# Last-chunk PSUM placement and tile hand-off at the tail, with prologue reordering across the scalar, vector and Pool engines

A Trainium2 kernel in raw Bass, reviewed for correctness before it was run.

## The reference

~~~python
import numpy as np
import jax
import jax.numpy as jnp
def _softmax(x, axis=-1):
    return jax.nn.softmax(x, axis=axis)
def _gelu(x):
    return jax.nn.gelu(x, approximate=True)
def _silu(x):
    return jax.nn.silu(x)
def _sigmoid(x):
    return jax.nn.sigmoid(x)
def _layernorm(x, axis=-1, eps=1e-05):
    m = jnp.mean(x, axis=axis, keepdims=True)
    v = jnp.var(x, axis=axis, keepdims=True)
    return (x - m) / jnp.sqrt(v + eps)
def _scatter_add(tgt, idx, src, axis=0):
    return tgt.at[idx].add(src)
def _segment_sum(src, seg, n):
    return jax.ops.segment_sum(src, seg, n)
kernel_name = 'mk_seq_postln_d1_jaxref_r4_cb6094'
def setup_inputs(seed: int=0):
    np.random.seed(seed)
    _w = jnp.asarray
    def _L0_attn_setup():
        import jax, jax.numpy as jnp
        import numpy as np
        B, T, D = (4, 1024, 256)
        def _rmsnorm(y, w):
            return y * jax.lax.rsqrt(jnp.mean(y * y, axis=-1, keepdims=True) + 1e-06) * w
        key = jax.random.key(seed)
        ks = jax.random.split(key, 6)
        std = np.sqrt(2.0 / D).astype(np.float32)
        return {'x': jax.random.normal(ks[0], (B, T, D), dtype=jnp.float32), 'Wr': jax.random.normal(ks[1], (D, D), dtype=jnp.float32) * std, 'Wk': jax.random.normal(ks[2], (D, D), dtype=jnp.float32) * std, 'Wv': jax.random.normal(ks[3], (D, D), dtype=jnp.float32) * std, 'Wo': jax.random.normal(ks[4], (D, D), dtype=jnp.float32) * std, 'decay': jnp.ones((D,), dtype=jnp.float32) * 0.99, 'ln_w': jnp.ones((D,), dtype=jnp.float32)}
    _L0_attn_in = _L0_attn_setup()
    def _L0_ffn_setup():
        import jax, jax.numpy as jnp
        import numpy as np
        def _binarize(w):
            alpha = jax.lax.stop_gradient(jnp.mean(jnp.abs(w), axis=1, keepdims=True))
            bw = alpha * jnp.sign(w)
            return w + jax.lax.stop_gradient(bw - w)
        key = jax.random.key(seed)
        k1, k2, k3, k4, k5 = jax.random.split(key, 5)
        D, H = (256, 1024)
        x = jax.random.normal(k1, (64, 196, D), dtype=jnp.float32)
        w1 = jax.random.normal(k2, (H, D), dtype=jnp.float32) * 0.02
        b1 = jax.random.normal(k3, (H,), dtype=jnp.float32) * 0.02
        w2 = jax.random.normal(k4, (D, H), dtype=jnp.float32) * 0.02
        b2 = jax.random.normal(k5, (D,), dtype=jnp.float32) * 0.02
        return {'x': x, 'w1': w1, 'b1': b1, 'w2': w2, 'b2': b2}
    _L0_ffn_in = _L0_ffn_setup()
    _d = {'L0_attn_x': _L0_attn_in['x'], 'L0_attn_Wr': _L0_attn_in['Wr'], 'L0_attn_Wk': _L0_attn_in['Wk'], 'L0_attn_Wv': _L0_attn_in['Wv'], 'L0_attn_Wo': _L0_attn_in['Wo'], 'L0_attn_decay': _L0_attn_in['decay'], 'L0_attn_ln_w': _L0_attn_in['ln_w'], 'L0_ffn_w1': _L0_ffn_in['w1'], 'L0_ffn_b1': _L0_ffn_in['b1'], 'L0_ffn_w2': _L0_ffn_in['w2'], 'L0_ffn_b2': _L0_ffn_in['b2']}
    _x0 = _d['L0_attn_x']
    _d['L0_attn_x'] = jax.random.normal(jax.random.fold_in(jax.random.key(seed), 1), (8, 2048, 256), dtype=_x0.dtype)
    del _x0
    return _d
def reference(L0_attn_x, L0_attn_Wr, L0_attn_Wk, L0_attn_Wv, L0_attn_Wo, L0_attn_decay, L0_attn_ln_w, L0_ffn_w1, L0_ffn_b1, L0_ffn_w2, L0_ffn_b2):
    def _L0_attn_ref(x, Wr, Wk, Wv, Wo, decay, ln_w):
        import jax, jax.numpy as jnp
        import numpy as np
        B, T, D = (4, 1024, 256)
        def _rmsnorm(y, w):
            return y * jax.lax.rsqrt(jnp.mean(y * y, axis=-1, keepdims=True) + 1e-06) * w
        Bsz, Tlen, Dm = x.shape
        r = jax.nn.sigmoid(jnp.einsum('btd,ed->bte', x, Wr))
        k = jnp.einsum('btd,ed->bte', x, Wk)
        v = jnp.einsum('btd,ed->bte', x, Wv)
        dec = jax.nn.sigmoid(decay)
        log_decay = jnp.log(jnp.clip(dec, 1e-07))
        t = jnp.arange(Tlen, dtype=x.dtype)[:, None]
        scale = jnp.exp(t * log_decay[None, :])
        kv = k * v
        cum = jnp.cumsum(kv / jnp.clip(scale, 1e-10)[None], axis=1)
        state = cum * scale[None]
        y = _rmsnorm(r * state, ln_w)
        return jnp.einsum('btd,ed->bte', y, Wo)
    def _L0_ffn_ref(x, w1, b1, w2, b2):
        import jax, jax.numpy as jnp
        import numpy as np
        def _binarize(w):
            alpha = jax.lax.stop_gradient(jnp.mean(jnp.abs(w), axis=1, keepdims=True))
            bw = alpha * jnp.sign(w)
            return w + jax.lax.stop_gradient(bw - w)
        bw1 = _binarize(w1)
        h = jnp.einsum('bsd,hd->bsh', x, bw1) + b1
        h = jax.nn.gelu(h, approximate=False)
        bw2 = _binarize(w2)
        out = jnp.einsum('bsh,dh->bsd', h, bw2) + b2
        return out
    x = L0_attn_x
    x = _layernorm(x + _L0_attn_ref(x, L0_attn_Wr, L0_attn_Wk, L0_attn_Wv, L0_attn_Wo, L0_attn_decay, L0_attn_ln_w), axis=-1)
    x = _layernorm(x + _L0_ffn_ref(x, L0_ffn_w1, L0_ffn_b1, L0_ffn_w2, L0_ffn_b2), axis=-1)
    return x
_drawn_inputs = setup_inputs
def setup_inputs(seed=0):
    import zlib
    import numpy as np
    out = dict(_drawn_inputs(seed))
    spreads = {'L0_attn_decay': (0.9900000095367432, 0.2), 'L0_attn_ln_w': (1.0, 0.2)}
    factors = {'L0_ffn_b1': 8.0, 'L0_ffn_b2': 2.923}
    for name, (base, spread) in spreads.items():
        noise = np.random.default_rng([zlib.crc32(name.encode()), seed]).standard_normal(out[name].shape)
        drawn = base * np.exp(spread * noise) if base else spread * noise
        out[name] = jnp.asarray(drawn.astype(out[name].dtype))
    for name, factor in factors.items():
        out[name] = (out[name] * factor).astype(out[name].dtype)
    return out
~~~

## The kernel before

This version passed the check below.

Parts that the change does not touch are left out, as marked.

~~~python
import concourse.bass as bass
from concourse import mybir
from contextlib import ExitStack
P = 128
def postln_layer_kernel(nc, x, Wr, Wk, Wv, Wo, decay, ln_w, w1, b1, w2, b2, out):
    fp32, fp16, i32 = mybir.dt.float32, mybir.dt.float16, mybir.dt.int32
    ALU, ACT, AX = mybir.AluOpType, mybir.ActivationFunctionType, mybir.AxisListType
    RMAX = bass.bass_isa.ReduceOp.max
    B, T, D = x.shape
    H = w1.shape[0]
    CH = 512
    CPB = T // CH
    NCH = B * CPB
    TT = CH // P
    DC = D // P
    HC = H // P
    TOP = 16384.0
    X1S = 2048.0
    YTOP = 32768.0
    HTOP = 32768.0
    TINY_ROOT = 1e-15
    TINY = 1e-30
    EPS_RMS, EPS_LN = 1e-6, 1e-5
    CLIP_SCALE, LOG_CLIP = 1e-10, 23.025850929940457
    CLIP_DEC = 1e-7
# ... lines 26 to 28 left out
    with ctx:
        def sb(name, shape, dt=fp32):
            return ctx.enter_context(nc.sbuf_tensor(name, shape, dt))
        def sem(name):
            return ctx.enter_context(nc.semaphore(name))
# ... lines 34 to 114 left out
        abs_w2 = hid[:, HC // 2:HC, :].rearrange("p (c a) t -> p c (a t)", c=DC)
        ps_o = ctx.enter_context(nc.psum_tensor("ps_o", [P, 2, CH], fp32))
        ps_f = ctx.enter_context(nc.psum_tensor("ps_f", [P, 2, CH], fp32))
        ps_r = ctx.enter_context(nc.psum_tensor("ps_r", [P, 3, CH], fp32))
        ps_s = ctx.enter_context(nc.psum_tensor("ps_s", [P, CH], fp32))
        f1_bank = [ps_f[:, 0, :], ps_f[:, 1, :], ps_r[:, 2, :]]
        NF = len(f1_bank)
        proj_bank = [ps_o[:, 0, :], ps_o[:, 1, :], ps_f[:, 0, :]]
        o_tok = ps_o[:, :, :].rearrange("p a (b d) -> p (a b) d", d=D)
        s_proj_in = [sem(f"proj_in_s{n}") for n in range(3)]
        s_wo_in, s_w1_in, s_w2_in = (sem(n) for n in ("wo_in_s", "w1_in_s", "w2_in_s"))
        s_small_in = sem("small_in_s")
        s_zeroed, s_ident, s_const = sem("zeroed_s"), sem("ident_s"), sem("const_s")
        s_wmax, s_wamax = sem("wmax_s"), sem("wamax_s")
        s_setup_pe, s_setup_ev, s_setup_v, s_setup_a = (sem(n) for n in ("setup_pe", "setup_ev", "setup_v", "setup_a"))
        s_sgn, s_wcopy, s_ready = sem("sgn_s"), sem("wcopy_s"), sem("weights_ready_s")
        s_winv, s_wscl, s_proj_hi, s_alpha, s_clip = sem("winv_s"), sem("wscl_s"), sem("proj_hi_s"), sem("alpha_s"), sem("clip_s")
        s_lnw, s_wo_hi = sem("lnw_s"), sem("wo_hi_s")
        s_passed = [sem("passed_pool_s"), sem("passed_dve_s")]
        s_x_in = [sem(f"x_in_s{n}") for n in range(CPB)]
        s_xmax, s_xscl, s_xun = sem("xmax_s"), sem("xscl_s"), sem("xun_s")
        s_xamax = sem("xamax_s")
# ... lines 137 to 153 left out
        def steps_of(eng, prologue, step):
# ... lines 155 to 158 left out
            for j in range(CPB):
                step((B - 1) * CPB + j, B - 1, j, CPB - j)
        def tile_groups(left):
            n = HC // 2 if left > 2 else 1
            return [slice(h, h + n) for h in range(0, HC, n)]
        block = ctx.enter_context(nc.Block())
        @block.sync
        def _(sp):
# ... lines 167 to 179 left out
            def step(i, b, j, left):
                if left > 4:
                    sp.wait_ge(s_u, TT * i + TT)
                    load(i + 4, b + 1, j)
                sp.wait_ge(s_zout, TT * i + TT)
                sp.dma_start(out_v[i], z_out[j % 2][:, :, :]).then_inc(s_stored[j % 2], 16)
            steps_of(sp, lambda: None, step)
            for n in range(2):
                sp.wait_ge(s_stored[n], 16 + 16 * NCH // 2)
        @block.tensor
        def _(pe):
            def transposes(dst, src, c):
                for dc in range(DC):
                    for tt in range(TT):
                        last = nc.tensor.transpose(dst[:, dc, tt * P:(tt + 1) * P],
                                                   src[:, tt, dc * P:(dc + 1) * P], ident[:, :])
                return last
            def TX(c, b, j, first=False):
                if not first:
                    pe.wait_ge(s_rk, 4 * c)
                pe.wait_ge(s_x_in[j], 16 * b + 16)
                transposes(ps_r, x_in[j], c).then_inc(s_tx, 1)
            def R(c, first, looped=True):
                pe.wait_ge(s_xh, c + 1)
                pe.wait_ge(s_xl, c + 1)
                for ec in range(DC):
                    for m in range(3):
# ... lines 207 to 210 left out
                        if m == 2 and not ec and looped:
                            pe.wait_ge(s_gelu, HC * c - 2 * HC + 6)
                        if first and not ec:
                            pe.wait_ge(s_setup_ev, m + 1)
                        n = 0
                        for w, xx in ((proj_hi, x_hi), (proj_hi, x_lo), (proj_lo, x_hi)):
                            for dc in range(DC):
                                last = nc.tensor.matmul(ps_r[:, m, :], w[:, m, dc, ec * P:(ec + 1) * P],
                                                        xx[:, dc, :], start=(n == 0), stop=(n == 3 * DC - 1))
                                n += 1
                        last.then_inc(s_proj, 1)
            def O(c, k):
                pe.wait_ge(s_ysqs, c + 1)
                if k:
                    pe.wait_ge(s_ms, c)
                if k == 1:
                    pe.wait_ge(s_alpha, HC + DC + 1)
                for tt in range(TT):
                    last = nc.tensor.matmul(ps_s[:, tt:tt + 1], y_sqs[:, tt * P:(tt + 1) * P], ones_col[:, :],
                                            start=True, stop=True)
                last.then_inc(s_sums, 1)
                pe.wait_ge(s_yh, c + 1)
                pe.wait_ge(s_yl, c + 1)
                if k == 0:
                    pe.wait_ge(s_wcopy, 2)
                if k >= 2:
                    pe.wait_ge(s_zmul, 2 * c - 2)
                elif k == 1:
                    pe.wait_ge(s_u, TT)
                for tt in range(TT):
                    n = 0
                    for dc in range(DC):
                        for yy, w in ((y_hi, wo_hi), (y_hi, wo_lo), (y_lo, wo_hi)):
                            last = nc.tensor.matmul(o_tok[:, tt, :], yy[:, dc, tt * P:(tt + 1) * P], w[:, dc, :],
                                                    start=(n == 0), stop=(n == 3 * DC - 1))
                            n += 1
                last.then_inc(s_o, 1)
            def T1(c, first):
                pe.wait_ge(s_x1, TT * c + TT)
                if not first:
                    pe.wait_ge(s_gelu, HC * c)
                transposes(ps_f, x1, c).then_inc(s_t1, 1)
            def F1(c, left):
                pe.wait_ge(s_x1h, c + 1)
                pe.wait_ge(s_x1l, c + 1)
                for hc in range(HC):
                    if hc == NF - 1:
                        pe.wait_ge(s_kv, DC * c + DC * min(left, 2))
                    if hc >= NF:
                        pe.wait_ge(s_gelu, HC * c + hc - NF + 1)
                    for dc in range(DC):
                        for n, xx in enumerate((x1_hi, x1_lo)):
                            last = nc.tensor.matmul(f1_bank[hc % NF], w1T[:, dc, hc * P:(hc + 1) * P],
                                                    xx[:, dc, :], start=(dc == 0 and n == 0),
                                                    stop=(dc == DC - 1 and n == 1))
                    last.then_inc(s_f1, 1)
            def F2(c, left):
                if left > 1:
                    pe.wait_ge(s_u, TT * c + 2 * TT)
                for tt in range(TT):
                    if tt == TT - 1 and left > 1:
                        T1(c + 1, False)
                    for hc in range(HC):
                        if tt == 0:
                            pe.wait_ge(s_hl, HC * c + hc + 1)
                        for n, hh in enumerate((hid_hi, hid_lo)):
                            last = nc.tensor.matmul(o_tok[:, tt, :], hh[:, hc, tt * P:(tt + 1) * P],
                                                    w2T[:, hc, :], start=(hc == 0 and n == 0),
                                                    stop=(hc == HC - 1 and n == 1))
                    if tt % 2:
                        last.then_inc(s_f2, 1)
            pe.wait_ge(s_ident, 2)
            TX(0, 0, 0, True)
            for n in range(3):
                pe.wait_ge(s_proj_in[n], 16)
                for dc in range(DC):
                    for ec in range(DC):
                        last = nc.tensor.transpose(proj_bank[n][:, dc * D + ec * P:dc * D + (ec + 1) * P],
                                                   proj_in[:, n, ec, dc * P:(dc + 1) * P], ident[:, :])
                last.then_inc(s_setup_pe, 1)
            def other_weights():
                pe.wait_ge(s_wo_in, 16)
                for dc in range(DC):
                    for ec in range(DC):
                        last = nc.tensor.transpose(ps_s[:, dc * D + ec * P:dc * D + (ec + 1) * P],
                                                   wo_in[:, ec, dc * P:(dc + 1) * P], ident[:, :])
                last.then_inc(s_setup_pe, 1)
                pe.wait_ge(s_sgn, 1)
                for dc in range(DC):
                    bank = ps_o[:, dc, :].bitcast(fp16)
                    for hc in range(HC):
                        last = nc.tensor.transpose(bank[:, hc * P:(hc + 1) * P],
                                                   w1_sgn[:, hc, dc * P:(dc + 1) * P], ident16[:, :])
                last.then_inc(s_setup_pe, 1)
            def w2_transposes():
                pe.wait_ge(s_sgn, 2)
                for half in range(2):
                    bank = ps_f[:, half, :].bitcast(fp16)
                    for h4 in range(HC // 2):
                        for dc in range(DC):
                            hc = half * (HC // 2) + h4
                            last = nc.tensor.transpose(bank[:, h4 * D + dc * P:h4 * D + (dc + 1) * P],
                                                       w2_sgn[:, dc, hc * P:(hc + 1) * P], ident16[:, :])
                last.then_inc(s_setup_pe, 1)
            def alpha_row():
                pe.wait_ge(s_setup_v, 3)
                pe.wait_ge(s_ms, 1)
                for dc in range(DC):
                    last = nc.tensor.matmul(ps_s[:, dc * P:(dc + 1) * P], alpha2_sq[:, dc, :], ident[:, :],
                                            start=True, stop=True)
                last.then_inc(s_setup_pe, 1)
            def prologue():
                R(0, True, looped=False)
# ... lines 324 to 327 left out
                O(0, 0)
                R(1, False, looped=False)
                pe.wait_ge(s_wcopy, 4)
                T1(0, True)
                TX(2, 0, 2)
                alpha_row()
                F1(0, NCH)
                O(1, 1)
            def step(i, b, j, left):
                if left > 2:
                    R(i + 2, False)
                F2(i, left)
                if left > 3:
                    TX(i + 3, b + (j + 3) // CPB, (j + 3) % CPB)
                if left > 1:
                    F1(i + 1, left - 1)
                if left > 2:
                    O(i + 2, 2)
            steps_of(pe, prologue, step)
        @block.scalar
        def _(act):
            def xh(c, j):
                act.wait_ge(s_tx, c + 1)
                act.wait_ge(s_xscl, c + 1)
                nc.scalar.activation(x_hi[:, :, :], ps_r[:, 0:DC, :], ACT.Copy,
                                     scale=x_scl[:, j, 0:1]).then_inc(s_xh, 1)
            def rk(c, j, ecs=range(DC)):
                act.wait_ge(s_xun, c + 1)
                for ec in ecs:
                    act.wait_ge(s_proj, 6 * c + 3 * ec + 1)
                    nc.scalar.activation(r_tanh[:, ec, :], ps_r[:, 0, :], ACT.Tanh,
                                         scale=x_scl[:, j, 2:3]).then_inc(s_rk, 1)
                    act.wait_ge(s_proj, 6 * c + 3 * ec + 2)
                    nc.scalar.activation(k_sb[:, ec, :], ps_r[:, 1, :], ACT.Copy,
                                         scale=x_scl[:, j, 3:4]).then_inc(s_rk, 1)
            def ysq(c):
                for ec in range(DC):
                    act.wait_ge(s_y, 2 * c + ec + 1)
                    nc.scalar.activation(y_sq[:, ec, :], y[:, ec, :], ACT.Square,
                                         accum_out=y_norm[:, 0, ec:ec + 1]).then_inc(s_ysq, 1)
            def yh(c):
                act.wait_ge(s_yscl, c + 1)
                nc.scalar.activation(y_hi[:, :, :], y[:, :, :], ACT.Copy, scale=y_scl[:, :]).then_inc(s_yh, 1)
            def x1h(c):
                act.wait_ge(s_t1, c + 1)
                nc.scalar.activation(x1_hi[:, :, :], ps_f[:, :, :], ACT.Copy, scale=X1S).then_inc(s_x1h, 1)
            def gelu(c, tiles=range(HC)):
                for hc in tiles:
                    act.wait_ge(s_f1, HC * c + hc + 1)
                    nc.scalar.activation(hid[:, hc, :], f1_bank[hc % NF], ACT.Gelu,
                                         bias=b1c[:, hc:hc + 1],
                                         scale=f1_scale[:, hc:hc + 1]).then_inc(s_gelu, 1)
            def hh(c, part):
                act.wait_ge(s_gelu, HC * c + part.stop)
                nc.scalar.activation(hid_hi[:, part, :], hid[:, part, :], ACT.Copy,
                                     scale=hid_scale[:, :]).then_inc(s_hh, part.stop - part.start)
            act.dma_start(lnw_c[:, :], ln_w.rearrange("(c p) -> p c", p=P),
                          allow_slow_non_contiguous=True).then_inc(s_small_in, 16)
            act.dma_start(dec_c[:, 0, :], decay.rearrange("(c p) -> p c", p=P),
                          allow_slow_non_contiguous=True).then_inc(s_small_in, 16)
            act.dma_start(b1c[:, :], b1.rearrange("(c p) -> p c", p=P),
                          allow_slow_non_contiguous=True).then_inc(s_small_in, 16)
            act.dma_start(b2r[:, :], b2.rearrange("(a d) -> a d", a=1).to_broadcast([P, D])).then_inc(s_small_in, 16)
            act.wait_ge(s_small_in, 64)
            nc.scalar.activation(dec_c[:, 1, :], dec_c[:, 0, :], ACT.Sigmoid).then_inc(s_setup_a, 1)
            xh(0, 0)
            act.wait_ge(s_setup_v, 1)
            nc.scalar.activation(dec_c[:, 2, :], dec_c[:, 1, :], ACT.Ln).then_inc(s_setup_a, 1)
            for n in range(3):
                act.wait_ge(s_setup_pe, n + 1)
                act.wait_ge(s_wscl, 1)
                nc.scalar.activation(proj_hi[:, n].rearrange("p c e -> p (c e)"), proj_bank[n], ACT.Copy,
                                     scale=w_scl[:, n:n + 1]).then_inc(s_proj_hi, 1)
            def clip_table(dc, part):
                nc.scalar.activation(clip_g[:, dc, part], steps[:, part], ACT.Exp, bias=log_clip[:, :],
                                     scale=dec_c[:, 2, dc:dc + 1]).then_inc(s_setup_a, 1)
            def wo_split_hi():
                act.wait_ge(s_setup_pe, 4)
                act.wait_ge(s_lnw, 1)
                for dc in range(DC):
                    nc.scalar.activation(wo_hi[:, dc, :], ps_s[:, dc * D:(dc + 1) * D], ACT.Copy,
                                         scale=lnw_scl[:, dc:dc + 1]).then_inc(s_wo_hi, 1)
            def alphas1():
                act.wait_ge(s_w1_in, 16)
                for hc in range(HC):
                    nc.scalar.activation(abs_w1[:, hc, :], w1_in[:, hc, :], ACT.Abs,
                                         accum_out=alpha1[:, hc:hc + 1]).then_inc(s_alpha, 1)
            def alphas2():
                act.wait_ge(s_w2_in, 16)
                for dc in range(DC):
                    nc.scalar.activation(abs_w2[:, dc, :], w2_in[:, dc, :], ACT.Abs,
                                         accum_out=alpha2[:, dc:dc + 1]).then_inc(s_alpha, 1)
            def w1_copies():
                act.wait_ge(s_setup_pe, 5)
                for dc in range(DC):
                    nc.scalar.activation(w1T[:, dc, :], ps_o[:, dc, :].bitcast(fp16), ACT.Copy).then_inc(s_wcopy, 1)
            def w2_copies():
                act.wait_ge(s_setup_pe, 6)
                for half in range(2):
                    dst = w2T[:, half * 4:half * 4 + 4, :].rearrange("p a d -> p (a d)")
                    nc.scalar.activation(dst, ps_f[:, half, :].bitcast(fp16), ACT.Copy).then_inc(s_wcopy, 1)
            def prologue():
                act.wait_ge(s_setup_a, 2)
                act.wait_ge(s_const, 1)
                for dc in range(DC):
                    clip_table(dc, slice(0, CH))
                rk(0, 0)
                xh(1, 1)
                alphas1()
                wo_split_hi()
                w1_copies()
                ysq(0)
                yh(0)
                alphas2()
                w2_copies()
                rk(1, 1, (0,))
                clip_table(0, slice(CH, T))
                rk(1, 1, (1,))
                clip_table(1, slice(CH, T))
                x1h(0)
                xh(2, 2)
                act.wait_ge(s_ready, 1)
                ysq(1)
                gelu(0, range(2))
                yh(1)
                gelu(0, range(2, HC))
                act.wait_ge(s_ready, 2)
                for part in tile_groups(NCH):
                    hh(0, part)
            def step(i, b, j, left):
                if left > 2:
                    rk(i + 2, (j + 2) % CPB)
                    ysq(i + 2)
                if left > 1:
                    x1h(i + 1)
                if left > 2:
                    yh(i + 2)
                if left > 3:
                    xh(i + 3, (j + 3) % CPB)
                if left > 3:
                    gelu(i + 1)
                    for part in tile_groups(left - 1):
                        hh(i + 1, part)
                elif left > 1:
                    for part in tile_groups(left - 1):
                        gelu(i + 1, range(part.start, part.stop))
                        if left > 2 or part.start % 2 == 0:
                            hh(i + 1, part)
            steps_of(act, prologue, step)
        @block.vector
        def _(dve):
            def xmax(c, b, j):
                dve.wait_ge(s_x_in[j], 16 * b + 16)
                nc.vector.tensor_reduce(x_max[:, j, 0:1], x_in[j][:, :, :], AX.XY, ALU.max,
                                        apply_absolute_value=True).then_inc(s_xmax, 1)
            def xl(c, j):
# ... lines 484 to 487 left out
            def kvs(c, j, ec):
                dve.wait_ge(s_proj, 6 * c + 3 * ec + 3)
                dve.wait_ge(s_rk, 4 * c + 2 * ec + 2)
                nc.vector.scalar_tensor_tensor(out=kv[:, ec, :], in0=ps_r[:, 2, :], scalar=x_scl[:, j, 4:5],
                                               in1=k_sb[:, ec, :], op0=ALU.mult,
                                               op1=ALU.mult).then_inc(s_kv, 1)
            def scans(c, j, ec):
                dve.wait_ge(s_kvg, 2 * c + ec + 1)
                first = state[(j + 1) % 2][:, ec, CH - 1:CH] if j % CPB else 0.0
# ... lines 497 to 502 left out
            def yl(c):
                dve.wait_ge(s_yh, c + 1)
                nc.vector.scalar_tensor_tensor(out=y_lo[:, :, :], in0=y[:, :, :], scalar=y_scl[:, :],
                                               in1=y_hi[:, :, :], op0=ALU.mult,
                                               op1=ALU.subtract).then_inc(s_yl, 1)
            def mean_sq(c):
                dve.wait_ge(s_sums, c + 1)
                nc.vector.tensor_scalar(ms[:, :], ps_s[:, 0:TT], 1.0 / D, 4.0 * EPS_RMS, ALU.mult,
                                        ALU.add).then_inc(s_ms, 1)
            def residual1(c, j):
                dve.wait_ge(s_rms, c + 1)
                dve.wait_ge(s_o, c + 1)
                for tt in range(TT):
                    nc.vector.scalar_tensor_tensor(out=u[:, tt, :], in0=o_tok[:, tt, :], scalar=rms[:, tt:tt + 1],
                                                   in1=x_in[j][:, tt, :], op0=ALU.mult,
                                                   op1=ALU.add).then_inc(s_u, 1)
                for tt in range(TT):
                    dve.wait_ge(s_u, TT * c + tt + 1)
                    nc.vector.bn_stats(u_st[:, tt, :], u[:, tt, :]).then_inc(s_ust, 1)
                dve.wait_ge(s_ust, TT * c + TT)
                stand_alone(dve)
                for tt in range(TT):
                    nc.vector.bn_aggr(u_mv[:, tt, :], u_st[:, tt, :]).then_inc(s_umv, 1)
            def norm1(c):
                dve.wait_ge(s_urstd, c + 1)
                for tt in range(TT):
                    nc.vector.tensor_scalar(x1[:, tt, :], u[:, tt, :], u_mv[:, tt, 0:1], u_rstd[:, tt:tt + 1],
                                            ALU.subtract, ALU.mult).then_inc(s_x1, 1)
            def x1l(c):
                dve.wait_ge(s_x1h, c + 1)
                nc.vector.scalar_tensor_tensor(out=x1_lo[:, :, :], in0=ps_f[:, :, :], scalar=X1S,
                                               in1=x1_hi[:, :, :], op0=ALU.mult,
                                               op1=ALU.subtract).then_inc(s_x1l, 1)
            def hl(c, part, n=None):
                if n is None:
                    dve.wait_ge(s_hh, HC * c + part.stop)
                elif n % 2 == 0:
                    dve.wait_ge(s_hh, HC * c + n // 2 + 1)
                else:
                    dve.wait_ge(s_hh_odd, n // 2 + 1)
                nc.vector.scalar_tensor_tensor(out=hid_lo[:, part, :], in0=hid[:, part, :], scalar=hid_scale[:, :],
                                               in1=hid_hi[:, part, :], op0=ALU.mult,
                                               op1=ALU.subtract).then_inc(s_hl, part.stop - part.start)
            def zmul(c, j, halves=range(2)):
                for half in halves:
                    dve.wait_ge(s_f2, 2 * c + half + 1)
                    nc.vector.tensor_tensor(z[j % 2][:, 2 * half:2 * half + 2, :], o_tok[:, 2 * half:2 * half + 2, :],
                                            alpha2r[:, :].unsqueeze(1).to_broadcast([P, 2, D]),
                                            ALU.mult).then_inc(s_zmul, 1)
            def zstats(c, j):
                for tt in range(TT):
                    dve.wait_ge(s_zadd, 2 * c + tt // 2 + 1)
                    nc.vector.bn_stats(z_st[:, tt, :], z[j % 2][:, tt, :]).then_inc(s_zst, 1)
# ... lines 556 to 603 left out
            def wo_scale():
# ... lines 605 to 609 left out
                link(nc.vector.reciprocal(w_scl[:, 3:4], w_max[:, 3:4]))
                nc.vector.tensor_scalar(lnw_scl[:, :], lnw_c[:, :], w_scl[:, 3:4], None, ALU.mult).then_inc(s_lnw, 1)
            def wo_split_lo():
                dve.wait_ge(s_wo_hi, DC)
                for dc in range(DC):
                    last = nc.vector.scalar_tensor_tensor(out=wo_lo[:, dc, :], in0=ps_s[:, dc * D:(dc + 1) * D],
                                                          scalar=lnw_scl[:, dc:dc + 1], in1=wo_hi[:, dc, :],
                                                          op0=ALU.mult, op1=ALU.subtract)
                last.then_inc(s_setup_v, 1)
            def sign(src, dst, landed):
                dve.wait_ge(landed, 16)
                link(nc.vector.tensor_scalar(dst[:, :, :], src[:, :, :], 0.0, None, ALU.is_lt))
                nc.vector.scalar_tensor_tensor(out=dst[:, :, :], in0=src[:, :, :], scalar=0.0, in1=dst[:, :, :],
                                               op0=ALU.is_gt, op1=ALU.subtract).then_inc(s_sgn, 1)
            def hidden_bound():
                dve.wait_ge(s_alpha, HC + DC)
                link(nc.vector.scalar_tensor_tensor(out=hid_bound[:, 0, :], in0=b1c[:, :], scalar=-1.0,
                                                    in1=b1c[:, :], op0=ALU.mult, op1=ALU.max))
                link(nc.vector.tensor_tensor(hid_bound[:, 1, :], hid_bound[:, 0, :], alpha1[:, :], ALU.add))
                nc.vector.tensor_reduce(w_max[:, 5:6], hid_bound[:, 1, :], AX.X, ALU.max).then_inc(s_wmax, 1)
                nc.vector.tensor_scalar_mul(f1_scale[:, :], alpha1[:, :], 1.0 / (D * X1S)).then_inc(s_ready, 1)
            def hidden_scale():
                dve.wait_ge(s_wamax, 3)
                link(nc.vector.tensor_scalar_max(w_max[:, 5:6], w_amax[:, 5:6], TINY))
                link(nc.vector.reciprocal(w_scl[:, 5:6], w_max[:, 5:6]))
                nc.vector.tensor_scalar_mul(hid_scale[:, :], w_scl[:, 5:6], HTOP).then_inc(s_ready, 1)
                link(nc.vector.tensor_scalar(alpha2[:, :], alpha2[:, :], w_max[:, 5:6], 1.0 / (H * HTOP), ALU.mult,
                                             ALU.mult))
                for dc in range(DC):
                    last = nc.vector.tensor_scalar(alpha2_sq[:, dc, :], ones_sq[:, :], alpha2[:, dc:dc + 1], None,
                                                   ALU.mult)
                last.then_inc(s_setup_v, 1)
            def alpha_rows():
                dve.wait_ge(s_setup_pe, 7)
                nc.vector.tensor_copy(alpha2r[:, :], ps_s[:, 0:D]).then_inc(s_alpha, 1)
                dve.wait_ge(s_alpha, HC + DC + 1)
            def clip_min(n, part):
                for dc in range(DC):
                    dve.wait_ge(s_setup_a, 3 + DC * n + dc)
                    nc.vector.tensor_scalar_min(clip_g[:, dc, part], clip_g[:, dc, part], 1.0).then_inc(s_clip, 1)
            def prologue():
                decay_rows()
                clip_min(0, slice(0, CH))
                xmax(1, 0, 1)
                wo_maxima()
                kvs(0, 0, 0)
                sign(w1_in, w1_sgn, s_w1_in)
                kvs(0, 0, 1)
                wo_scale()
                scans(0, 0, 0)
                scans(0, 0, 1)
                wo_split_lo()
                sign(w2_in, w2_sgn, s_w2_in)
                yl(0)
                xl(1, 1)
                mean_sq(0)
                residual1(0, 0)
                kvs(1, 1, 0)
                hidden_bound()
                norm1(0)
                kvs(1, 1, 1)
                hidden_scale()
                x1l(0)
                clip_min(1, slice(CH, T))
                alpha_rows()
                xmax(2, 0, 2)
                scans(1, 1, 0)
                scans(1, 1, 1)
                xl(2, 2)
                yl(1)
                xmax(3, 0, 3)
                mean_sq(1)
                hl(0, tile_groups(NCH)[0])
            def step(i, b, j, left):
                if left > 1:
                    residual1(i + 1, (j + 1) % CPB)
                parts = tile_groups(left)
                if left > 2:
                    kvs(i + 2, (j + 2) % CPB, 0)
                    hl(i, parts[1])
                    scans(i + 2, (j + 2) % CPB, 0)
                    kvs(i + 2, (j + 2) % CPB, 1)
                if left > 1:
                    norm1(i + 1)
                if left > 2:
                    scans(i + 2, (j + 2) % CPB, 1)
                zmul(i, j, (0,))
                if left > 4:
                    xmax(i + 4, b + 1, j)
                if left > 1:
                    x1l(i + 1)
                if left > 2:
                    yl(i + 2)
                zmul(i, j, (1,))
                if left > 3:
                    xl(i + 3, (j + 3) % CPB)
                zstats(i, j)
                if left == 3:
                    for part in tile_groups(left - 1)[:4]:
                        hl(i + 1, part)
                if left == 2:
                    for n, part in enumerate(tile_groups(left - 1)):
                        hl(i + 1, part, n)
                norm2(i, b, j)
                if left > 2:
                    mean_sq(i + 2)
                if left > 3:
                    hl(i + 1, tile_groups(left - 1)[0])
                if left == 3:
                    for part in tile_groups(left - 1)[4:]:
                        hl(i + 1, part)
            steps_of(dve, prologue, step)
        @block.gpsimd
        def _(pool):
            def scales(c, j):
                pool.wait_ge(s_xmax, c + 1)
                stand_alone(pool)
                nc.gpsimd.partition_all_reduce(x_max[:, j, 1:2], x_max[:, j, 0:1], P, RMAX).then_inc(s_xamax, 1)
                pool.wait_ge(s_xamax, c + 1)
                stand_alone(pool)
# ... lines 730 to 733 left out
            def unscales(c, j):
                nc.gpsimd.tensor_tensor(x_scl[:, j, 2:5], w_inv[:, :],
                                        x_scl[:, j, 1:2].to_broadcast([P, 3]), ALU.mult).then_inc(s_xun, 1)
            def gate(c, j, ecs=range(DC)):
                for ec in ecs:
                    pool.wait_ge(s_kv, 2 * c + ec + 1)
# ... lines 740 to 759 left out
            def root_rms(c):
# ... lines 761 to 764 left out
                nc.gpsimd.tensor_tensor(rms[:, :], root[:, :], y_inv[:, 1:2].to_broadcast([P, TT]),
                                        ALU.mult).then_inc(s_rms, 1)
            def root_u(c):
                pool.wait_ge(s_umv, TT * c + TT)
                stand_alone(pool)
# ... lines 770 to 777 left out
            def hh_odd(c, part):
                pool.wait_ge(s_gelu, HC * c + part.stop)
                nc.gpsimd.tensor_scalar(hid_hi[:, part, :], hid[:, part, :], hid_scale[:, :], 1.0, ALU.mult,
                                        ALU.mult).then_inc(s_hh_odd, 1)
            def zadd(c, j):
                pool.wait_ge(s_x1b, c + 1)
                for half in range(2):
                    pool.wait_ge(s_zmul, 2 * c + half + 1)
                    part = z[j % 2][:, 2 * half:2 * half + 2, :]
                    nc.gpsimd.tensor_tensor(part, part, x1b[j % 2][:, 2 * half:2 * half + 2, :],
# ... lines 788 to 811 left out
            def prologue():
# ... lines 813 to 815 left out
                unscales(1, 1)
                pool.wait_ge(s_wmax, 5)
                nc.gpsimd.partition_all_reduce(w_amax[:, 3:5], w_max[:, 3:5], P, RMAX).then_inc(s_wamax, 1)
                pool.wait_ge(s_clip, DC)
                gate(0, 0)
                pool.wait_ge(s_lnw, 1)
                y_scale(0)
                ysqs(0)
                root_rms(0)
                root_u(0)
                pool.wait_ge(s_wmax, 6)
                nc.gpsimd.partition_all_reduce(w_amax[:, 5:6], w_max[:, 5:6], P, RMAX).then_inc(s_wamax, 1)
                pool.wait_ge(s_clip, 2 * DC)
                gate(1, 1)
                scales(2, 2)
                unscales(2, 2)
                y_scale(1)
                ysqs(1)
                add_b2(0, 0)
                scales(3, 3)
                unscales(3, 3)
                root_rms(1)
            def step(i, b, j, left):
                if left > 1:
                    root_u(i + 1)
                if left > 2:
                    gate(i + 2, (j + 2) % CPB)
                if left > 1:
                    add_b2(i + 1, j + 1)
                if left > 2:
                    y_scale(i + 2)
                    ysqs(i + 2)
                zadd(i, j)
                if left > 4:
                    scales(i + 4, j)
                    unscales(i + 4, j)
                root_z(i)
                if left == 2:
                    for part in tile_groups(left - 1)[1::2]:
                        hh_odd(i + 1, part)
                if left > 2:
                    root_rms(i + 2)
            steps_of(pool, prologue, step)
_INS = ['L0_attn_x', 'L0_attn_Wr', 'L0_attn_Wk', 'L0_attn_Wv', 'L0_attn_Wo', 'L0_attn_decay', 'L0_attn_ln_w',
        'L0_ffn_w1', 'L0_ffn_b1', 'L0_ffn_w2', 'L0_ffn_b2']
_OUTS = [((8, 2048, 256), 'float32')]
def kernel(**inputs):
# ... lines 863 to 868 left out
    for name in _INS:
        a = _np.ascontiguousarray(inputs[name])
        arrays[f"in_{name}_dram"] = a
        args.append(nc.dram_tensor(f"in_{name}_dram", a.shape, _mybir.dt.from_np(a.dtype), kind="ExternalInput").ap())
    for i, (shape, dtype) in enumerate(_OUTS):
        dt = _mybir.dt.from_np(_np.dtype(dtype))
        args.append(nc.dram_tensor(f"out_{i}_dram", shape, dt, kind="ExternalOutput").ap())
# ... lines 876 to 880 left out
~~~

## The change

The change shortens both ends of a hand-synchronised, software-pipelined layer kernel. At the tail, the last chunk's attention output goes to the idle banks 0 and 1 of `ps_r`, so it need not wait for `s_zmul` ≥ 60, the end of `zmul(29)`. The last FFN product runs hidden-tile-outermost over four separate banks, so each tile is consumed as soon as it is split. Pool now shares the high-half split for the last two chunks instead of one. In the prologue, work on the critical path moves ahead of the alpha sums, and the clip, gate and scan work of chunk 1 is interleaved per half.

~~~diff
--- before.py
+++ after.py
@@ -120,8 +120,10 @@
         f1_bank = [ps_f[:, 0, :], ps_f[:, 1, :], ps_r[:, 2, :]]
         NF = len(f1_bank)
         proj_bank = [ps_o[:, 0, :], ps_o[:, 1, :], ps_f[:, 0, :]]
         o_tok = ps_o[:, :, :].rearrange("p a (b d) -> p (a b) d", d=D)
+        o_last = ps_r[:, 0:2, :].rearrange("p a (b d) -> p (a b) d", d=D)
+        f2_last = [ps_o[:, 0, 0:D], ps_o[:, 1, 0:D], ps_r[:, 0, 0:D], ps_r[:, 1, 0:D]]
         s_proj_in = [sem(f"proj_in_s{n}") for n in range(3)]
         s_wo_in, s_w1_in, s_w2_in = (sem(n) for n in ("wo_in_s", "w1_in_s", "w2_in_s"))
         s_small_in = sem("small_in_s")
         s_zeroed, s_ident, s_const = sem("zeroed_s"), sem("ident_s"), sem("const_s")
@@ -218,9 +220,10 @@
                                 last = nc.tensor.matmul(ps_r[:, m, :], w[:, m, dc, ec * P:(ec + 1) * P],
                                                         xx[:, dc, :], start=(n == 0), stop=(n == 3 * DC - 1))
                                 n += 1
                         last.then_inc(s_proj, 1)
-            def O(c, k):
+            def O(c, k, last_chunk=False):
+                dst = o_last if last_chunk else o_tok
                 pe.wait_ge(s_ysqs, c + 1)
                 if k:
                     pe.wait_ge(s_ms, c)
                 if k == 1:
@@ -232,17 +235,17 @@
                 pe.wait_ge(s_yh, c + 1)
                 pe.wait_ge(s_yl, c + 1)
                 if k == 0:
                     pe.wait_ge(s_wcopy, 2)
-                if k >= 2:
+                if k >= 2 and not last_chunk:
                     pe.wait_ge(s_zmul, 2 * c - 2)
                 elif k == 1:
                     pe.wait_ge(s_u, TT)
                 for tt in range(TT):
                     n = 0
                     for dc in range(DC):
                         for yy, w in ((y_hi, wo_hi), (y_hi, wo_lo), (y_lo, wo_hi)):
-                            last = nc.tensor.matmul(o_tok[:, tt, :], yy[:, dc, tt * P:(tt + 1) * P], w[:, dc, :],
+                            last = nc.tensor.matmul(dst[:, tt, :], yy[:, dc, tt * P:(tt + 1) * P], w[:, dc, :],
                                                     start=(n == 0), stop=(n == 3 * DC - 1))
                             n += 1
                 last.then_inc(s_o, 1)
             def T1(c, first):
@@ -263,11 +266,25 @@
                             last = nc.tensor.matmul(f1_bank[hc % NF], w1T[:, dc, hc * P:(hc + 1) * P],
                                                     xx[:, dc, :], start=(dc == 0 and n == 0),
                                                     stop=(dc == DC - 1 and n == 1))
                     last.then_inc(s_f1, 1)
+            def F2_last(c):
+                pe.wait_ge(s_u, TT * c + TT)
+                pe.wait_ge(s_zmul, 2 * c)
+                for hc in range(HC):
+                    pe.wait_ge(s_hl, HC * c + hc + 1)
+                    for tt in range(TT):
+                        for n, hh in enumerate((hid_hi, hid_lo)):
+                            last = nc.tensor.matmul(f2_last[tt], hh[:, hc, tt * P:(tt + 1) * P],
+                                                    w2T[:, hc, :], start=(hc == 0 and n == 0),
+                                                    stop=(hc == HC - 1 and n == 1))
+                        if hc == HC - 1 and tt % 2:
+                            last.then_inc(s_f2, 1)
             def F2(c, left):
-                if left > 1:
+                if left > 2:
                     pe.wait_ge(s_u, TT * c + 2 * TT)
+                else:
+                    pe.wait_ge(s_zmul, 2 * c)
                 for tt in range(TT):
                     if tt == TT - 1 and left > 1:
                         T1(c + 1, False)
                     for hc in range(HC):
@@ -335,15 +352,18 @@
                 O(1, 1)
             def step(i, b, j, left):
                 if left > 2:
                     R(i + 2, False)
-                F2(i, left)
+                if left > 1:
+                    F2(i, left)
+                else:
+                    F2_last(i)
                 if left > 3:
                     TX(i + 3, b + (j + 3) // CPB, (j + 3) % CPB)
                 if left > 1:
                     F1(i + 1, left - 1)
                 if left > 2:
-                    O(i + 2, 2)
+                    O(i + 2, 2, left == 3)
             steps_of(pe, prologue, step)
         @block.scalar
         def _(act):
             def xh(c, j):
@@ -432,26 +452,27 @@
                 for dc in range(DC):
                     clip_table(dc, slice(0, CH))
                 rk(0, 0)
                 xh(1, 1)
+                wo_split_hi()
+                ysq(0)
+                w1_copies()
+                yh(0)
                 alphas1()
-                wo_split_hi()
-                w1_copies()
-                ysq(0)
-                yh(0)
                 alphas2()
                 w2_copies()
+                clip_table(0, slice(CH, T))
                 rk(1, 1, (0,))
-                clip_table(0, slice(CH, T))
+                clip_table(1, slice(CH, T))
                 rk(1, 1, (1,))
-                clip_table(1, slice(CH, T))
                 x1h(0)
+                act.wait_ge(s_ready, 1)
+                gelu(0, range(1))
                 xh(2, 2)
-                act.wait_ge(s_ready, 1)
+                gelu(0, range(1, 4))
                 ysq(1)
-                gelu(0, range(2))
+                gelu(0, range(4, HC))
                 yh(1)
-                gelu(0, range(2, HC))
                 act.wait_ge(s_ready, 2)
                 for part in tile_groups(NCH):
                     hh(0, part)
             def step(i, b, j, left):
@@ -470,9 +491,9 @@
                         hh(i + 1, part)
                 elif left > 1:
                     for part in tile_groups(left - 1):
                         gelu(i + 1, range(part.start, part.stop))
-                        if left > 2 or part.start % 2 == 0:
+                        if part.start % 2 == 0:
                             hh(i + 1, part)
             steps_of(act, prologue, step)
         @block.vector
         def _(dve):
@@ -508,13 +529,13 @@
             def mean_sq(c):
                 dve.wait_ge(s_sums, c + 1)
                 nc.vector.tensor_scalar(ms[:, :], ps_s[:, 0:TT], 1.0 / D, 4.0 * EPS_RMS, ALU.mult,
                                         ALU.add).then_inc(s_ms, 1)
-            def residual1(c, j):
+            def residual1(c, j, src=o_tok):
                 dve.wait_ge(s_rms, c + 1)
                 dve.wait_ge(s_o, c + 1)
                 for tt in range(TT):
-                    nc.vector.scalar_tensor_tensor(out=u[:, tt, :], in0=o_tok[:, tt, :], scalar=rms[:, tt:tt + 1],
+                    nc.vector.scalar_tensor_tensor(out=u[:, tt, :], in0=src[:, tt, :], scalar=rms[:, tt:tt + 1],
                                                    in1=x_in[j][:, tt, :], op0=ALU.mult,
                                                    op1=ALU.add).then_inc(s_u, 1)
                 for tt in range(TT):
                     dve.wait_ge(s_u, TT * c + tt + 1)
@@ -532,18 +553,24 @@
                 dve.wait_ge(s_x1h, c + 1)
                 nc.vector.scalar_tensor_tensor(out=x1_lo[:, :, :], in0=ps_f[:, :, :], scalar=X1S,
                                                in1=x1_hi[:, :, :], op0=ALU.mult,
                                                op1=ALU.subtract).then_inc(s_x1l, 1)
-            def hl(c, part, n=None):
-                if n is None:
+            def hl(c, part, tail=None):
+                if tail is None:
                     dve.wait_ge(s_hh, HC * c + part.stop)
-                elif n % 2 == 0:
-                    dve.wait_ge(s_hh, HC * c + n // 2 + 1)
+                elif part.start % 2 == 0:
+                    dve.wait_ge(s_hh, HC * (NCH - 2) + HC // 2 * tail + part.start // 2 + 1)
                 else:
-                    dve.wait_ge(s_hh_odd, n // 2 + 1)
+                    dve.wait_ge(s_hh_odd, HC // 2 * tail + part.start // 2 + 1)
                 nc.vector.scalar_tensor_tensor(out=hid_lo[:, part, :], in0=hid[:, part, :], scalar=hid_scale[:, :],
                                                in1=hid_hi[:, part, :], op0=ALU.mult,
                                                op1=ALU.subtract).then_inc(s_hl, part.stop - part.start)
+            def zmul_last(c, j):
+                for tt in range(TT):
+                    dve.wait_ge(s_f2, 2 * c + tt // 2 + 1)
+                    last = nc.vector.tensor_tensor(z[j % 2][:, tt, :], f2_last[tt], alpha2r[:, :], ALU.mult)
+                    if tt % 2:
+                        last.then_inc(s_zmul, 1)
             def zmul(c, j, halves=range(2)):
                 for half in halves:
                     dve.wait_ge(s_f2, 2 * c + half + 1)
                     nc.vector.tensor_tensor(z[j % 2][:, 2 * half:2 * half + 2, :], o_tok[:, 2 * half:2 * half + 2, :],
@@ -642,10 +669,10 @@
             def alpha_rows():
                 dve.wait_ge(s_setup_pe, 7)
                 nc.vector.tensor_copy(alpha2r[:, :], ps_s[:, 0:D]).then_inc(s_alpha, 1)
                 dve.wait_ge(s_alpha, HC + DC + 1)
-            def clip_min(n, part):
-                for dc in range(DC):
+            def clip_min(n, part, dcs=range(DC)):
+                for dc in dcs:
                     dve.wait_ge(s_setup_a, 3 + DC * n + dc)
                     nc.vector.tensor_scalar_min(clip_g[:, dc, part], clip_g[:, dc, part], 1.0).then_inc(s_clip, 1)
             def prologue():
                 decay_rows()
@@ -662,28 +689,29 @@
                 sign(w2_in, w2_sgn, s_w2_in)
                 yl(0)
                 xl(1, 1)
                 mean_sq(0)
+                xmax(2, 0, 2)
+                hidden_bound()
                 residual1(0, 0)
+                clip_min(1, slice(CH, T), (0,))
                 kvs(1, 1, 0)
-                hidden_bound()
                 norm1(0)
+                scans(1, 1, 0)
                 kvs(1, 1, 1)
                 hidden_scale()
+                clip_min(1, slice(CH, T), (1,))
                 x1l(0)
-                clip_min(1, slice(CH, T))
                 alpha_rows()
-                xmax(2, 0, 2)
-                scans(1, 1, 0)
                 scans(1, 1, 1)
                 xl(2, 2)
+                xmax(3, 0, 3)
                 yl(1)
-                xmax(3, 0, 3)
                 mean_sq(1)
                 hl(0, tile_groups(NCH)[0])
             def step(i, b, j, left):
                 if left > 1:
-                    residual1(i + 1, (j + 1) % CPB)
+                    residual1(i + 1, (j + 1) % CPB, o_tok if left > 2 else o_last)
                 parts = tile_groups(left)
                 if left > 2:
                     kvs(i + 2, (j + 2) % CPB, 0)
                     hl(i, parts[1])
@@ -692,33 +720,37 @@
                 if left > 1:
                     norm1(i + 1)
                 if left > 2:
                     scans(i + 2, (j + 2) % CPB, 1)
-                zmul(i, j, (0,))
+                if left > 1:
+                    zmul(i, j, (0,))
                 if left > 4:
                     xmax(i + 4, b + 1, j)
                 if left > 1:
                     x1l(i + 1)
                 if left > 2:
                     yl(i + 2)
-                zmul(i, j, (1,))
+                if left > 1:
+                    zmul(i, j, (1,))
+                else:
+                    zmul_last(i, j)
                 if left > 3:
                     xl(i + 3, (j + 3) % CPB)
                 zstats(i, j)
                 if left == 3:
                     for part in tile_groups(left - 1)[:4]:
-                        hl(i + 1, part)
+                        hl(i + 1, part, 0)
                 if left == 2:
-                    for n, part in enumerate(tile_groups(left - 1)):
-                        hl(i + 1, part, n)
+                    for part in tile_groups(left - 1):
+                        hl(i + 1, part, 1)
                 norm2(i, b, j)
                 if left > 2:
                     mean_sq(i + 2)
                 if left > 3:
                     hl(i + 1, tile_groups(left - 1)[0])
                 if left == 3:
                     for part in tile_groups(left - 1)[4:]:
-                        hl(i + 1, part)
+                        hl(i + 1, part, 0)
             steps_of(dve, prologue, step)
         @block.gpsimd
         def _(pool):
             def scales(c, j):
@@ -821,15 +853,17 @@
                 pool.wait_ge(s_lnw, 1)
                 y_scale(0)
                 ysqs(0)
                 root_rms(0)
-                root_u(0)
                 pool.wait_ge(s_wmax, 6)
                 nc.gpsimd.partition_all_reduce(w_amax[:, 5:6], w_max[:, 5:6], P, RMAX).then_inc(s_wamax, 1)
-                pool.wait_ge(s_clip, 2 * DC)
-                gate(1, 1)
                 scales(2, 2)
                 unscales(2, 2)
+                root_u(0)
+                pool.wait_ge(s_clip, DC + 1)
+                gate(1, 1, (0,))
+                pool.wait_ge(s_clip, 2 * DC)
+                gate(1, 1, (1,))
                 y_scale(1)
                 ysqs(1)
                 add_b2(0, 0)
                 scales(3, 3)
@@ -849,9 +883,9 @@
                 if left > 4:
                     scales(i + 4, j)
                     unscales(i + 4, j)
                 root_z(i)
-                if left == 2:
+                if left in (2, 3):
                     for part in tile_groups(left - 1)[1::2]:
                         hh_odd(i + 1, part)
                 if left > 2:
                     root_rms(i + 2)
~~~

## The check

The check is the build for the chip, then a run in the instruction-level simulator with its race detector on. The run must end, and the outputs must be finite and agree with the reference within bounds. The ways it can end:

A. it passes
B. a data race: two accesses to the same memory (SBUF, PSUM or DRAM) that nothing orders, a PSUM bank conflict among them
C. a semaphore race: a wait that different increments can meet, or an increment or clear that is not ordered with a wait and can change what the wait sees
D. deadlock or hang: instructions wait on each other for ever, whether the build finds the cycle, the simulator stops, or the run times out
E. NaN or inf turns up in an output or on the way
F. wrong values: finite, but they differ from the reference by more than the check allows
G. a read of memory that was never written or still holds another tile's data, or an access out of bounds
H. the build refuses the kernel: no space, an operand or instruction that the hardware rules do not allow, or a check of the builder such as low-precision accumulation
I. the chip stops the program with an error

## The review, before the run

The tail has `left` = 4, 3, 2, 1 at i = 28 to 31, with TT=4, DC=2, HC=8, NCH=32.

**`ps_r` banks 0 and 1 (new writer O(31)).** The earlier users are R(31), read by `rk(31)`. O(31) drops the `s_zmul` wait and has no direct `s_rk` wait. The order is transitive. `kvs(31,·,1)` waits `s_rk` ≥ 128, then `s_kv`, gate, `s_kvg`, scans, `s_y`, ysq and Pool lead to `s_ysqs` ≥ 32 on PE. No TX follows TX(31). F1 uses only bank 2. `residual1(31)` receives `o_last` at `left` == 2 and waits `s_o` ≥ 32. Source and destination agree: O(30) and `residual1(30)` both use `o_tok`.

**`ps_o`.** F2(30) used to rely on O(31) and `s_u` for a free bank. It now waits `s_zmul` ≥ 60, which is zmul(0..29). `residual1(30)` was already covered by F2(29)'s `s_u` ≥ 124. `F2_last` waits `s_u` ≥ 128, so `o_last` has been read, and `s_zmul` ≥ 62, so zmul(30) is done.

**Accumulation groups.** `F2_last` keeps four groups open at once. `f2_last` puts each in its own 2 KiB bank, so no start flag clears another group's written bits (the Trainium skill's PSUM page gives the bank as the zero region). `zmul_last` reads the `ps_o` banks at `s_f2` 63 while PE may still write the `ps_r` banks, which are disjoint. ACT's `gelu(31)` reads bank 2 of `ps_r`, also disjoint.

**Counts.** `s_f2` rises at hc=7 for tt=1 and tt=3, giving 63 and 64, as `zmul_last` waits. `s_zmul` gets two increments, matching zadd(31) at 63 and 64. `s_hh` is 240 after chunk 29, then four even tiles per chunk. `HC * (NCH - 2) + HC // 2 * tail + part.start // 2 + 1` gives 241..244 and 245..248. `s_hh_odd` gives 1..4 and 5..8 from `left in (2, 3)`. ACT skips the odd tiles for both chunks, so each tile has one writer.

**`hid`, `hid_hi`, `hid_lo` reuse.** Pool's odd write for chunk 30 follows `s_gelu`, hence F1(30), hence PE's F2(29) reads. `gelu(31)` follows F2(30), which waited `s_hl`, which waited `s_hh_odd`. Safe.

**Tail deadlock.** Pool at i=29 runs `root_z(29)`, four `hh_odd`, then `root_rms(31)`. DVE's `hl(30)` tiles 0–3 come after `zstats(29)`, so `root_z` is already fed. `hh_odd` needs only gelu(30). `root_rms(31)` needs `mean_sq(31)`, which needs O(31)'s sums after F1(30). DVE's later tiles do not need `root_rms`. T1(31) needs `norm1(31)`, which precedes `zmul(30)`. No cycle.

**Prologue deadlock.** `hidden_bound` now precedes `residual1(0,0)` and needs `s_alpha` 10. ACT reaches `alphas2` after `yh(0)`, which needs only Pool's `y_scale(0)`. Pool's `s_wmax` 6 wait comes from `hidden_bound`, now before `residual1`, so moving `root_u(0)` later is sound. `scales(2,2)` needs `xmax(2)`, also moved up. `clip_min` waits `s_setup_a` 5 and 6, in ACT's order. `gate(1,1,(0,))` waits `s_clip` 3, and the second half waits 4. `ysq(1)` between gelu tiles needs `scans(1,1,1)`, which needs `alpha_rows`; PE's `alpha_row` precedes F1(0). F1(0) at hc=3 needs one gelu, already issued.

**Prologue reuse.** `scans(1,1,0)` overwrites `y` after `yl(0)`, which follows `yh(0)` and `ysq(0)`. `xh(2)` follows TX(2), hence R(1). The abs scratch in `hid` is ordered before gelu(0) by `s_alpha` and then `s_ready`. `ps_s` keeps its order through the PE waits.

**Shapes and numerics.** `o_last` merges contiguous banks, operands are [P,256] fp32, and the products and sums keep their precision.

**Least trust:** `alphas1` moved behind `w1_copies` and `yh(0)`. The allocations are not all shown, so a staging buffer shared with `w1T` or `y_hi` cannot be excluded. Nothing visible suggests one.

A 0.87, B 0.04, C 0.01, D 0.03, E 0.01, F 0.02, G 0.01, H 0.01, I 0.00

Forecast: A.

## The result

The version passed the check.

## Which parts matter

Each of these was run through the same check:

- the change without its part at lines 244 to 345 (from `last = nc.tensor.matmul(o_tok[:, tt, :], yy[:, dc, tt * P:(tt + 1) * P`) of the kernel before: failed with a data race ("PsumBankConflict: PSUM bank conflict (core 0): DVE READ(ps_o) and the earlier PE WRITE(ps_o) both use PSUM bank 1, partitions 0-31, and nothing orders them: the earlier instruction is PE instruction #5657 and engine DVE is only synchronized with PE instructions through #5650. Two engines may not access one 2048-byte PSUM bank within the same 32-partition quadrant at the same time, reads included and whether or not their bytes overlap (here partitions 0-127 on PE and 0-127 on DVE): the bank is one single-ported RAM per partition and the hardware does not ")
- the change without its part at lines 709 to 853 (from `hl(i + 1, part)`) of the kernel before: deadlocked ("DeadlockException: Deadlock detected! / simulate(): machine quiescent with 8 timeline(s) still parked — deadlock: /   core 0 I-2181: parked on SemWait { wait: SyncWait { sync_type: semaphore, id: 172, ant_name: Some("f1_s"), wait_mode: sem_ge_imm, wait_value: Some(1), wait_reg: None }, receive_overhead_ns: 8 }")

## Why

**The FFN product of the last chunk.** `F2_last` puts its four token tiles in four different banks: `f2_last = [ps_o[:, 0, 0:D], ps_o[:, 1, 0:D], ps_r[:, 0, 0:D], ps_r[:, 1, 0:D]]`. `s_f2` rises to 63 after tile 1 and to 64 after tile 3. `zmul_last` waits for 63 before it reads tiles 0 and 1, both in `ps_o`. PE can then be writing only tiles 2 and 3, in `ps_r`.

The first run with a part left out shows how tightly this layout and the reader are bound. PE there keeps the old `F2`, which writes `o_tok`: tiles 0 and 1 in `ps_o` bank 0, tiles 2 and 3 in bank 1. `zmul_last` still reads `ps_o[:, 1, 0:D]` at `s_f2` = 63, while tile 2 is being written to that bank. This reading fits the message, a DVE read and a PE write of `ps_o` on bank 1. The instruction numbers are not tied to a trip here.

The separate banks also protect the sums. The hidden-tile loop is outermost, so four groups stay open. With two groups in one bank, the second group's `start` would clear the first group's written bits, and the first group's next matmul would overwrite instead of add (the Trainium skill, PSUM page; not run).

**`O(31)` in `ps_r` banks 0 and 1.** It skips the `s_zmul` wait and needs `rk(31)` to be done. `kvs(31)` for the second half waits `s_rk` ≥ 128, and its result leads on towards `y` and `s_ysqs` ≥ 32, which PE awaits. Parts of that chain (gate, scans, ysqs) stand in lines left out. `residual1(31)` takes `o_last` at `left` == 2, so writer and reader agree.

**Counts at the tail.** ACT has raised `s_hh` to 240 by the end of chunk 29, then adds four for each of the two last chunks. `hl` waits for 241 to 244, then 245 to 248. Pool's `hh_odd` gives 1 to 4, then 5 to 8, because of `if left in (2, 3)`. With `left == 2` alone, nobody would split the odd tiles of chunk 30 (not run by itself).

**The chunk-1 clip, gate and scan order.** DVE's order is `clip_min(1, slice(CH, T), (0,))`, then `scans(1, 1, 0)`, and only later `clip_min(1, slice(CH, T), (1,))`. Pool's order is a wait for `s_clip` ≥ `DC + 1` = 3, `gate(1, 1, (0,))`, a wait for 4, `gate(1, 1, (1,))`. The first clip call gives 3 before the scan, so the first gate can run.

The second run puts back Pool's old `pool.wait_ge(s_clip, 2 * DC)` ahead of both gates.
- DVE stands at `scans(1, 1, 0)`, which waits `s_kvg` ≥ 3. The fourth `s_clip` increment lies behind it in DVE's order.
- Pool stands at `s_clip` ≥ 4. The first gate, by its place the supplier of `s_kvg`, lies behind that wait.

Each waits for the other. `hidden_scale` is behind DVE's scan, so PE stays in `alpha_row` at `s_setup_v` ≥ 3. `F1(0)` comes after `alpha_row`, so ACT waits at its first gelu for `s_f1` ≥ 1, the one wait the message prints.

**Pool's `scales(2, 2)` ahead of `root_u(0)`.** It needs `xmax(2, 0, 2)`, now placed before `residual1(0, 0)`. Left in its old place after `alpha_rows()`, it would sit behind `norm1(0)`, which waits for `root_u(0)`: another cycle (not run).

**Not settled.** Both runs remove large mixed parts. The second stops in the prologue, so it says nothing of its tail edits. No single new wait was removed. Those on `s_zmul` in `F2` and `F2_last` look redundant, since `s_hl` already follows the earlier DVE work. ACT's reordering was not tested apart, and the staging buffers' allocations are left out.

## On a chip

No chip run is shown. Activation tables approximate each function, fitted to a per-function error budget (the Trainium skill, "ScalarE: Activation LUTs"); the margin against the reference on a chip is not shown. A bank collision missed by the simulator would normally end with status 1004 and could corrupt data, near the edge of the overlap even without that error (the PSUM page).

## The review in hindsight

The forecast was right. Two of its steps bear on the runs: the bank check ("`zmul_last` reads the `ps_o` banks at `s_f2` 63 while PE may still write the `ps_r` banks, which are disjoint") and the prologue counts ("`gate(1,1,(0,))` waits `s_clip` 3, and the second half waits 4"). The runs with parts left out show that both places carry weight.

One real weakness lies in the prologue passage. It gives the two `s_clip` values without saying why the split is required: `scans(1, 1, 0)` now precedes the second `clip_min` call, so a single wait for 4 would close a cycle between DVE and Pool. Setting the two engines' lists side by side would have shown it. "Least trust" went instead to `alphas1` and a staging buffer that might be shared. That could not be closed from the lines printed, and nothing run points to it.

## What to carry to other kernels

When one engine's sequence is split in halves and other work is put between them, check whether that work needs anything the other engine does after its wait for the full count. If it does, that wait closes a cycle, as the second run shows: split it too, or move the work behind the second half. When an accumulator moves to other PSUM banks, compare the writer's and the reader's bank for every tile at every semaphore value: two engines using disjoint columns of one bank in the same quadrant at once still conflict, as the first run's message says. Before interleaving accumulation groups that each use `start` in the same 32-partition quadrants, check that each has a bank of its own.
